# A change to a kernel

A Trainium2 kernel in raw Bass. Each change is traced through the code before it is run; then its result is given, and at the end why.

## The inputs

From the reference program:

~~~python
kernel_name = 'mk_cond_resid_d2_seqx_r2_b5b44a'
~~~

The reference program's inputs, by name, type and shape:

~~~text
x: float32 [8, 1024, 512]
cond_2048: float32 [8, 1024]
L0_cond_q_weight: float32 [512, 512]
L0_cond_k_weight: float32 [512, 512]
L0_cond_v_weight: float32 [512, 512]
L0_cond_w_weight: float32 [512, 512]
L0_cond_u_weight: float32 [512, 512]
L1_cond_W_in: float32 [2048, 512]
L1_cond_W_conv: float32 [1024, 1, 4]
L1_cond_b_conv: float32 [1024]
L1_cond_ln_g: float32 [1024]
L1_cond_ln_b: float32 [1024]
L1_cond_W_xproj: float32 [48, 1024]
L1_cond_W_dt: float32 [16, 16]
L1_cond_b_dt: float32 [16]
L1_cond_A_log: float32 [16]
L1_cond_D: float32 [1024]
L1_cond_W_out: float32 [512, 1024]
~~~

## The kernel

This version passes the check below. Parts that the changes do not touch are left out, as marked.

~~~python
from collections import deque
from contextlib import ExitStack
from itertools import count
import numpy as np
import concourse.bass as bass
from concourse import mybir
F32 = mybir.dt.float32
F32R = mybir.dt.float32r
BF16 = mybir.dt.bfloat16
ACT = mybir.ActivationFunctionType
ALU = mybir.AluOpType
AX = mybir.AxisListType
P = 128
HID = 512
HEADS = 16
DH = HID // HEADS
GH = P // DH
GROUPS = HEADS // GH
# ... lines 19 to 29 left out
UNIT = 8
HALVES = (slice(0, BANK), slice(BANK, 2 * BANK))
# ... lines 32 to 39 left out
class Plan:
# ... lines 41 to 44 left out
    def put(self, piece, signals=()):
        assert piece not in self.place, piece
        self.place[piece] = len(self.pieces)
        self.pieces.append(piece)
        for name, by in signals:
            if name not in self.sems:
                self.sems[name] = self.ctx.enter_context(self.nc.semaphore(f"{self.name}_{name}"))
                self.counts[name] = ([], [])
            at, value = self.counts[name]
            value.append((value[-1] if value else 0) + by)
            at.append(self.place[piece])
    def carry(self, name, sem, value):
        self.sems[name], self.counts[name] = sem, ([-1], [value])
    def before(self, name, piece):
        if name not in self.counts:
            return 0
        at, value = self.counts[name]
        n = bisect_left(at, self.place[piece])
        return value[n - 1] if n else 0
# ... lines 64 to 69 left out
class Waits:
    def __init__(self, engine):
        self.engine, self.met = engine, {}
    def wait_ge(self, sem, value):
        if value > 0 and value > self.met.get(sem.name, 0):
            self.met[sem.name] = value
            self.engine.wait_ge(sem, value)
LOAD_AHEAD = 8
PE_LATE = 0.2
class Order:
    ENGINES = ("PE", "ACT", "DVE", "POOL", "SP")
    def __init__(self, plan, banks, lag):
        self.plan, self.lag = plan, lag
        self.now = dict.fromkeys(self.ENGINES, 0.0)
        self.free = dict.fromkeys(range(banks), 0.0)
        self.done, self.lanes, self.step = {}, [], -1
        self.warm, self.last = None, {"DVE": deque(maxlen=12), "ACT": deque(maxlen=12)}
        self.port, self.open, self.before, self.late = {"DVE": 0.0, "POOL": 0.0}, None, None, None
# ... lines 88 to 91 left out
        for item in items:
# ... lines 93 to 97 left out
    def ready(self, item):
        at = 0.0
        for piece in item["after"]:
            if piece not in self.done:
                return None
            engine, end = self.done[piece]
# ... lines 104 to 159 left out
        self.plan.warm[piece] = m, max(seen)[1] if seen else None
        self.plan.put(piece)
        self.now["PE"] = self.free[m] = start + took
    def place(self, item, engine, start):
        plan, piece, group = self.plan, item["piece"], item["group"]
# ... lines 165 to 168 left out
        plan.put(piece, [(name.format(m=m), by) for name, by in item["signals"]])
        end = start + item["took"]
# ... lines 171 to 188 left out
def item(engine, took, piece, after=(), signals=(), take=None, group=None, give=False, lands=0.0, step=None, port=False,
         hot=False):
    return {"engine": engine, "took": took, "piece": piece, "after": after, "signals": signals, "take": take,
            "group": group, "give": give, "lands": lands, "step": step, "due": 0.0, "side": False,
            "port": port, "hot": hot}
# ... lines 194 to 199 left out
def attention_plan(plan, B, TT, NQ):
    plan.bank = {}
    order = Order(plan, 8, (0.2, 0.2))
    EXP, SIDE = (0, 1, 2, 3), (2, 3, 4, 5)
    U, n_steps = B * GROUPS, NQ * TT
# ... lines 205 to 208 left out
        out, put = lane()
# ... lines 210 to 221 left out
    def normalise_batch(b):
        out, put = lane()
        for tt in range(TT):
            s = tt % 2
            if b:
                old = ("nb_nrm", b, tt - 2) if tt > 1 else ("sb_st", b, TT - 2 + tt)
                put("SP", 0.6, ("nb_ld", b, tt), (old,), [(f"ld_xn{s}", 16)], lands=3.0)
                put("POOL", 1.3, ("nb_mul", b, tt), (("nb_ld", b, tt),), [("pool_n", 1)])
            old = ("nb_tr", b, tt - 1) if tt else ("nb_tr", b - 1, TT - 1)
            put("ACT", 0.8, ("nb_nrm", b, tt), (("nb_mul", b, tt), ("sb_r", b)) * (b > 0) + ((old,) if b or tt else ()),
                [("act_n", 1)])
            g = ("nb_tr", b, tt)
            put("PE", 0.5, g, (("nb_nrm", b, tt),), [("pe_m{m}", 1)], take=SIDE, group=g)
            put("ACT", 0.6, ("nb_ev", b, tt), (g,) + ((("pm", b * GROUPS - 1, 2 * NQ - 1, HT - 1),) if b else ()),
                [("act_m{m}", 1)], group=g, give=True)
        return out
    def make_values(b):
        out, put = lane()
        put("SP", 0.6, ("mv_row", b), (("mv_o", b - 1, TT - 1),) if b else (("nb_ev", 0, TT - 1),),
            [("ld_vrow", 16)], lands=3.0)
        first = () if b else (("pm", 0, 2 * NQ - 1, HT - 1),)
        used = tuple(("C", b * GROUPS - 2 - k, n_steps - 1) for k in range(3)) if b else ()
        used += (("sk_tr", b - 1, TT - 1),) if b else ()
        for tt in range(TT):
            g = ("mv", b, tt)
            for it in range(HT):
                put("PE", 0.88, ("mv_mm", b, tt, it), first + tuple(("nb_ev", b, t) for t in range(tt + 1)),
                    [("pe_m{m}", 1)] if it == HT - 1 else [], take=SIDE if it == 0 else None, group=g)
            put("DVE", 0.9, ("mv_o", b, tt), (("mv_mm", b, tt, HT - 1), ("mv_row", b)) + used, [("dve_v", 1), ("dve_m{m}", 1)],
                group=g, give=True)
        return out
    def skip_path(b):
        out, put = lane()
        for tt in range(TT):
            s = tt % 2
            old = ("sk_st", b, tt - 2) if tt > 1 else ("sk_st", b - 1, TT - 2 + tt)
            put("SP", 0.6, ("sk_ld", b, tt), (old,) if b or tt > 1 else (), [(f"ld_sk{s}", 16)], lands=3.0)
            g = ("sk_tr", b, tt)
            put("PE", 0.5, g, (("mv_o", b, TT - 1),), [("pe_m{m}", 1)], take=SIDE, group=g)
            old = ("sk_mm", b, tt - 1, HT - 1) if tt else ("sk_mm", b - 1, TT - 1, HT - 1)
            put("ACT", 0.6, ("sk_c", b, tt), (g,) + ((old,) if b or tt else ()), [("act_m{m}", 1)], group=g, give=True)
            g = ("sk", b, tt)
            for it in range(HT):
                put("PE", 0.88, ("sk_mm", b, tt, it), (("sk_c", b, tt), ("sw", b, 1, HT - 1)),
                    [("pe_m{m}", 1)] if it == HT - 1 else [], take=SIDE if it == 0 else None, group=g)
            put("DVE", 0.7, ("sk_o", b, tt), (("sk_mm", b, tt, HT - 1), ("sk_ld", b, tt)), [("dve_m{m}", 1)], group=g, give=True)
            put("SP", 0.6, ("sk_st", b, tt), (("sk_o", b, tt),), [(f"st_xs{s}", 16)], lands=4.0)
        return out
    def scale_weights(b, n):
        out, put = lane()
        last = ("f_mm", "sk_mm")[n]
        put("SP", 1.2, ("sw_ld", b, n), (("sw", b - 1, n, HT - 1), (last, b - 1, TT - 1, HT - 1)) if b else (),
            [(f"ld_row{n}", 16), (f"ld_wwu{n}", 16)], lands=6.0)
        for ot in range(HT):
            put("POOL", 1.3, ("sw", b, n, ot), (("sw_ld", b, n),), [("pool_w", 1)])
        return out
    def finish_batch(b):
        out, put = lane()
        for tt in range(TT):
            s = tt % 2
            old = ((kind, b, tt - 2) if tt > 1 else (kind, b - 1, TT - 2 + tt) for kind in ("f_st", "f_tr"))
            put("SP", 0.6, ("f_ld", b, tt), (("sk_st", b, tt),) + (tuple(old) if b or tt > 1 else ()), [(f"ld_xf{s}", 16)],
                lands=3.0)
            g = ("f", b, tt)
            for it in range(HT):
                put("PE", 0.88, ("f_mm", b, tt, it), (("D", (b + 1) * GROUPS - 1, NQ - 1), ("sw", b, 0, HT - 1)),
                    [("pe_m{m}", 1)] if it == HT - 1 else [], take=SIDE if it == 0 else None, group=g)
            put("DVE", 0.7, ("f_add", b, tt), (("f_mm", b, tt, HT - 1), ("f_ld", b, tt)), [("dve_m{m}", 1)], group=g, give=True)
            put("SP", 0.6, ("f_st", b, tt), (("f_add", b, tt),), [(f"st_x2{s}", 16)], lands=4.0)
            g = ("f_tr", b, tt)
            put("PE", 0.5, g, (("f_add", b, tt),), [("pe_m{m}", 1)], take=SIDE, group=g)
            old = ("f_sT", b, tt - 1) if tt else ("f_sT", b - 1, TT - 1)
            put("ACT", 0.6, ("f_c", b, tt), (g,) + ((old,) if b or tt else ()), [("act_m{m}", 1)], group=g, give=True)
            put("SP", 0.6, ("f_sT", b, tt), (("f_c", b, tt),), [("st_x2T", 16)], lands=4.0)
        return out
    def project(u):
        out, put = lane()
        put("SP", 1.2, ("wqk", u), (("pm", u - 1, 2 * NQ - 1, HT - 1),) if u else (), [("ld_wqk0", 16), ("ld_wqk1", 16)], lands=4.0)
        for k in range(2 * NQ):
            g = ("pm", u, k)
            for it in range(HT):
                put("PE", 0.88, ("pm", u, k, it), (("wqk", u),) + tuple(("nb_ev", u // GROUPS, t) for t in range(TT)),
                    [("pe_m{m}", 1)] if it == HT - 1 else [], take=SIDE if it == 0 else None, group=g)
            old = ("cat", u, k - 2) if k > 1 else ("cat", u - 1, 2 * NQ - 2 + k)
            put("ACT", 0.6, ("hi", u, k), (("pm", u, k, HT - 1),) + (((*old, 0), (*old, 1)) if u or k > 1 else ()),
                [("act_hi", 1)])
            put("DVE", 0.76, ("lo", u, k), (("hi", u, k),), [("dve_m{m}", 1)], group=g, give=True)
            for part, engine in enumerate(("SP", "ACT")):
                put(engine, 3.3, ("cat", u, k, part), (("lo", u, k),) + ((("S", u - 2, n_steps - 1, GH - 1),) if u > 1 else ()),
                    [(f"ld_hat{k}{part}", 96)], lands=3.0)
        return out
    def maxima(u):
        out, put = lane()
        for j in range(GH * n_steps):
            g = ("mx", u, j)
            _, _, qc, kc = score_tile(j, TT, NQ)
# ... lines 318 to 324 stand in the diff
        put("DVE", 0.3, ("ml", u), (("mh", u),), [("dve_m{m}", 1)], group=g, give=True)
        put("SP", 1.2, ("mst", u), (("ml", u),) + ((("S", u - 2, n_steps - 1, GH - 1),) if u > 1 else ()),
            [(f"ld_mrow{u % 2}", 32)], lands=4.0)
        return out
    def attend(u):
        out, put_ = lane()
        b, g = divmod(u, GROUPS)
        def put(t, *a, **k):
            put_(*a, **k)
            out[-1]["due"] = u * n_steps + t - 1.0
        for n in range(n_steps + 3):
            if n < n_steps:
# ... lines 337 to 340 left out
                else:
                    v = u * n_steps + n - 2
                    v -= 2 if v % TT == 0 else 0
                    last = ("N", v // n_steps, v % n_steps // TT) if v % TT == TT - 1 else None
                    old = lambda h: (("C", v // n_steps, v % n_steps), last or ("A", v // n_steps, v % n_steps, h)) if v >= 0 else ()
                for h in range(GH):
                    s = ("S", u, n, h)
                    put(n, "PE", 0.24, s, (("mst", u),) if n == 0 else (), [("pe_m{m}", 1)], take=EXP, group=s,
                        step=u * n_steps + n)
                    put(n, "ACT", 0.6, ("E", u, n, h), (s,) + old(h), [("act_m{m}", 1)], group=s, give=True)
            if 0 < n <= n_steps:
                k = n - 1
                c, kt = divmod(k, TT)
                put(n - 0.5, "PE", 1.0, ("C", u, k), tuple(("E", u, k, h) for h in range(GH)) + (("mv_o", b, TT - 1),),
                    [("pe_av", 1)], take=(6 + (u * NQ + c) % 2,) if kt == 0 else None, group=("av", u, c))
                if 0 < kt < TT - 1:
                    for h in range(GH):
                        put(n - 0.5, "POOL", 1.28, ("A", u, k, h), (("E", u, k, h),) + (
                            (("C", u, k - 1),) if kt == 1 else (("A", u, k - 1, h),)), [("pool_acc", 1)])
            if n and n % TT == 0:
                c = n // TT - 1
                g = ("N", u, c)
                put(n, "PE", 1.95, g, tuple(("A", u, c * TT + TT - 2, h) for h in range(GH)), [("pe_m{m}", 1)], take=SIDE, group=g)
# ... lines 364 to 369 left out
    for items in (normalise_batch(0), make_values(0), project(0), maxima(0)):
# ... lines 371 to 375 left out
    order.lane(whole)
    for u in range(U):
# ... lines 378 to 398 stand in the diff
    def __init__(self, nc, ctx, d, ident, ones32, B, S):
        self.d, self.ident, self.ones32 = d, ident, ones32
        self.B, self.TT, self.QC = B, S // P, min(BANK, S)
# ... lines 402 to 405 left out
        TT, QC, NQ = self.TT, self.QC, self.NQ
# ... lines 407 to 419 left out
        self.mx2 = sb("mx2", [P, GH * TT, NQ])
        self.mx = sb("mx", [P, GH * TT])
        self.mrow = sb("mrow", [GH * TT, 2, P], F32R)
# ... lines 423 to 425 left out
        self.acc = sb("acc", [P, 2, GH, QC])
# ... lines 427 to 431 left out
        self.rows = sbs("rows", [B, 3, HID])
        setup.close()
        self.qhat = sb("qhat", [P, 2, GH, S], F32R)
        self.khat = sb("khat", [P, 2, GH, S], F32R)
        self.prob = sb("prob", [P, 2 * GH, QC])
# ... lines 437 to 442 left out
        self.plan = Plan(nc, ctx, "a")
        attention_plan(self.plan, B, TT, NQ)
        self.sem = self.plan.sems
# ... lines 446 to 457 left out
    def empty(self, w, m, piece):
        for name in (f"act_m{m}", f"dve_m{m}"):
            w.wait_ge(self.sem.get(name), self.plan.before(name, piece))
# ... lines 461 to 471 left out
        plan, sem = self.plan, self.sem
        c, n = divmod(k, 2)
        s, to = u % 2, (self.qhat, self.khat)[n]
# ... lines 475 to 485 left out
        B, TT, plan, sem = self.B, self.TT, self.plan, self.sem
# ... lines 487 to 501 left out
        d, sem, w = self.d, self.sem, Waits(sp)
# ... lines 503 to 514 left out
    def sync(self, sp):
        d, sem, plan, w, TT, QC = self.d, self.sem, self.plan, Waits(sp), self.TT, self.QC
        tiles = lambda a: a.rearrange("(t p) o -> p t o", p=P)
        for p in plan.pieces:
            kind, *at = p
            if kind == "sb_row":
                b, = at
                w.wait_ge(sem["s_pool"], TT)
                w.wait_ge(sem["pool_n"], plan.before("pool_n", p))
# ... lines 524 to 541 left out
            elif kind == "mv_row":
                b, = at
                w.wait_ge(sem["dve_v"], plan.before("dve_v", p))
                if b == 0:
                    w.wait_ge(sem["s_dve"], 6)
                    sp.dma_start(d["rows"], self.rows[:, :, :]).then_inc(sem["st_rows"], 16)
                    w.wait_ge(sem["st_rows"], 16)
                sp.dma_start(self.brow[:, 1, :], d["rows"][b, 0].partition_broadcast(P)).then_inc(sem["ld_vrow"], 16)
            elif kind == "sw_ld":
                b, n = at
                w.wait_ge(sem["pool_w"], plan.before("pool_w", p))
                sp.dma_start(self.brow[:, 2 + n, :], d["rows"][b, 1 + n].partition_broadcast(P)).then_inc(
# ... lines 554 to 557 left out
            elif kind == "sk_ld":
                b, tt = at
                s = tt % 2
                w.wait_ge(sem[f"st_xs{s}"], plan.before(f"st_xs{s}", p))
# ... lines 562 to 576 left out
            elif kind == "f_st":
# ... lines 578 to 580 left out
                sp.dma_start(d["x2"][b, tt * P:(tt + 1) * P, :], self.xf[:, s, :]).then_inc(sem[f"st_x2{s}"], 16)
# ... lines 582 to 608 left out
        sem, w, B = self.sem, Waits(pe), self.B
# ... lines 610 to 627 left out
    def tensor(self, pe):
        sem, plan, w, TT, QC = self.sem, self.plan, Waits(pe), self.TT, self.QC
        ident, bank = self.ident, self.bank
        w.wait_ge(sem["s_dve"], 5)
        for p in plan.pieces:
# ... lines 633 to 708 left out
            elif kind == "mt":
                u, = at
                m = plan.bank[p]
                w.wait_ge(sem["dve_mx"], plan.after("dve_mx", ("mxr", u)))
                self.empty(w, m, p)
                pe.transpose(bank[m][0:GH * TT, 0:P], self.mx[:, :], ident[:, :]).then_inc(sem[f"pe_m{m}"], 1)
# ... lines 715 to 725 left out
            elif kind == "C":
# ... lines 727 to 732 left out
                for h in range(GH):
                    self.of_bank(w, "act", ("S", u, n, h), ("E", u, n, h))
                    of = self.acc[:, a, h, :] if kt == 0 else self.prob[:, (n % 2) * GH + h, :]
                    mm = pe.matmul(bank[6 + a][h * DH:(h + 1) * DH, 0:QC], self.value(b, kt, g)[:, h * DH:(h + 1) * DH],
                                   of, start=kt == 0, stop=kt == TT - 1)
# ... lines 738 to 753 left out
    def scalar_setup(self, act):
        sem, w = self.sem, Waits(act)
# ... lines 756 to 768 left out
        for j in range(3):
            w.wait_ge(sem["s_dve"], (3, 4, 5)[j])
            act.activation(self.rows[:, j, :], self.rows[:, j, :], ACT.Sqrt).then_inc(sem["s_act"], 1)
    def scalar(self, act):
        sem, plan, w, TT, QC, bank = self.sem, self.plan, Waits(act), self.TT, self.QC, self.bank
        w.wait_ge(sem["x_dve"], 2 * TT + 3)
        for p in plan.pieces:
# ... lines 776 to 810 left out
            elif kind == "f_c":
# ... lines 812 to 814 left out
                w.wait_ge(sem["st_x2T"], plan.before("st_x2T", p))
# ... lines 816 to 829 left out
            elif kind == "mh":
# ... lines 831 to 836 left out
                act.activation(self.mrow[:, 0, :], bank[m][0:GH * TT, 0:P], ACT.Copy, scale=-1.0).then_inc(
# ... lines 838 to 862 left out
            elif kind == "R":
# ... lines 864 to 866 left out
                w.wait_ge(sem.get("dve_norm"), plan.before("dve_norm", p))
                act.activation(self.rsum[:, :], bank[m][:, 0:QC], ACT.Copy).then_inc(sem[f"act_m{m}"], 1)
    def vector_setup(self, dve):
        sem, w, B, TT = self.sem, Waits(dve), self.B, self.TT
# ... lines 871 to 888 left out
        for j in range(3):
            w.wait_ge(sem["s_pe"], 2 + j)
            dve.tensor_scalar(self.rows[:, j, :], self.misc[(j + 1) % 2][0:B, :], EPS_DEMOD, None, ALU.add).then_inc(
                sem["s_dve"], 1)
        w.wait_ge(sem["s_act"], 10)
        dve.reciprocal(self.rows[:, :, :], self.rows[:, :, :]).then_inc(sem["x_dve"], 1)
        w.wait_ge(sem["ld_s2"], 16)
        w.wait_ge(sem["x_dve"], 2 * TT + 4)
        dve.tensor_tensor(self.rows[:, 0, :], self.rows[:, 0, :], self.s2row[:, :], ALU.mult).then_inc(sem["s_dve"], 1)
    def vector(self, dve):
        sem, plan, w, TT, QC, bank = self.sem, self.plan, Waits(dve), self.TT, self.QC, self.bank
        for p in plan.pieces:
# ... lines 901 to 956 left out
            elif kind == "mr":
                u, j = at
                m = plan.bank["mx", u, j]
                h, qt, _, c = score_tile(j, TT, self.NQ)
                self.of_bank(w, "pe", ("mx", u, j), ("mx", u, j))
                w.wait_ge(sem.get("dve_mx"), plan.before("dve_mx", p))
                dve.tensor_reduce(self.mx2[:, h * TT + qt, c:c + 1], bank[m][:, 0:QC], AX.X, ALU.max).then_inc(
                    sem[f"dve_m{m}"], 1)
            elif kind == "mxr":
# ... lines 966 to 970 left out
                dve.tensor_reduce(self.mx[:, :], self.mx2[:, :, :], AX.X, ALU.max).then_inc(sem["dve_mx"], 1)
# ... lines 972 to 994 left out
        sem, w = self.sem, Waits(pool)
# ... lines 996 to 999 left out
    def gpsimd(self, pool):
        sem, plan, w, TT = self.sem, self.plan, Waits(pool), self.TT
# ... lines 1002 to 1004 left out
        for p in plan.pieces:
# ... lines 1006 to 1019 left out
            elif kind == "A":
# ... lines 1021 to 1028 left out
                pool.tensor_tensor(self.acc[:, a, h, :], self.acc[:, a, h, :], self.prob[:, (n % 2) * GH + h, :],
                                   ALU.add).then_inc(sem["pool_acc"], 1)
LAST_ROOMS = (6,), (0, 1, 2, 3, 4, 5), (7,)
PARTS, EARLY = 4, 6
# ... lines 1033 to 1039 stand in the diff
def room_before(i, b, room, NCH, B):
    if i == NCH - 1:
        at = LAST_ROOMS[room].index(b)
# ... lines 1043 to 1047 left out
def scan_plan(plan, B, NCH, TOK):
    HB, HC = B // 2, TOK // 2
    plan.bank, plan.pace, plan.diag = {}, {}, []
# ... lines 1051 to 1054 left out
    def expand(i, some):
        done = lambda k: (("out", (i - 1) * TOK + WIDE * k + WIDE - 4),) if i else ()
        return [item("POOL", 1.27, ("ex", i, WIDE * k // HC, k % (HC // WIDE)), (("d3", i),) + done(k), [("pool_ex", 1)], port=True)
                for k in some]
    def prepare():
        out = []
        put = lambda *a, **k: out.append(item(*a, **k))
# ... lines 1062 to 1072 left out
        put("DVE", 1.0, ("g0",), tuple(("f_mm", tt, HT - 1) for tt in range(NCH)), [("dve_set", 1)])
        return out
    def outputs(tiles):
        out = []
        put = lambda *a, **k: out.append(item(*a, **k))
        for tt in tiles:
            s = tt % 2
            put("SP", 0.6, ("f_ld", tt), (("f_st", tt - 2), ("f_tr", tt - 2)) if tt > 1 else (), [(f"ld_xf{s}", 16)], lands=3.0)
# ... lines 1081 to 1091 left out
    def convolve(i, banks, halves=range(2)):
        out = []
        put = lambda *a, **k: out.append(item(*a, **k))
        read = lambda i, hb, ct: (("cm", i, hb, ct, TAPS - 1) if by_matmul(i, hb, ct) else ("tap", i, hb, ct, TAPS - 2),)
        for hb in halves:
            old = (i - 1 + hb, 1 - hb)
            was = lambda *piece: (piece,) if i or hb else ()
            turned = (("f_sT", i),) if hb else ()
            put("SP", 2.0 if i or hb else 0.1, ("lx", i, hb), was("xr", *old, CT - 1, HT - 1) + turned, [("ld_x2T", 16 * HT)],
                lands=5.0 if i or hb else 0.1)
# ... lines 1102 to 1161 left out
    def rows(i, banks):
        out = []
        put = lambda *a, **k: out.append(item(*a, **k))
        for hb in range(2):
            old = (i - 1 + hb, 1 - hb)
            was = lambda *piece: (piece,) if i or hb else ()
            for bb in range(HB + 1):
                if bb < HB:
# ... lines 1170 to 1174 left out
                    for half in range(2):
                        put("POOL", 1.27, ("a3", i, hb, bb, half), (("a2", i, hb, bb, half),) + (
                            (("sdx", i, hb, bb - 1),) if bb else was("sdx", *old, HB - 1)), [("pool_x", 1)], port=True)
# ... lines 1178 to 1180 left out
                    put("SP", 0.55, ("sdx", i, hb, bb), (("a3", i, hb, bb, 1),), [("st_dx", 16)], lands=4.0)
                if bb:
                    bb -= 1
                    put("ACT", 1.06, ("hi", i, hb, bb), (("a2", i, hb, bb, 1),) + (
                        (("shi", i, hb, bb - 2), ("lo", i, hb, bb - 2, 1)) if bb > 1 else was("shi", *old, HB - 2 + bb)),
                        [("act_hi", 1)])
                    put("ACT", 1.06, ("sq", i, hb, bb), (("a2", i, hb, bb, 1),) + was("nmul", *old), [("act_sq", 1)])
                    put("SP", 0.55, ("shi", i, hb, bb), (("hi", i, hb, bb),), [(f"st_xhi{bb % 2}", 16)], lands=4.0)
                    put("SP", 0.55, ("slo", i, hb, bb), (("lo", i, hb, bb, 1),), [(f"st_xlo{bb}", 16)], lands=4.0)
# ... lines 1190 to 1200 left out
    def gates():
        out = []
        put = lambda *a, **k: out.append(item(*a, **k))
        for b in range(B):
            was = lambda *piece: (piece,) if b else ()
            put("SP", 0.6, ("lz", b), was("zm", b - 1, 1, HT - 1), [("ld_gx0", 16)], lands=7.0)
            for half in range(2):
# ... lines 1208 to 1211 left out
                put("ACT", 0.6, ("zo", b, half), (("zm", b, half, HT - 1),) + was("sz", b - 1), [("act_m{m}", 1)], group=g, give=True)
            put("SP", 0.6, ("sz", b), (("zo", b, 1),), [("st_z", 16)], lands=4.0)
        return out
    def back():
        out = []
# ... lines 1217 to 1229 stand in the diff
                ("yo", 2): (("xr", i, 1, CT - 1, HT - 1),)}
        def gate_rows(b):
            had = room_before(i, b, room, NCH, B)
            put("SP", 0.6, ("fg", i, b, room), (("gm", *had, 1, HT - 1, room),) if had else (("zm", B - 1, 1, HT - 1),), [(f"ld_gx{room}", 16)], lands=7.0)
        for n in range(len(batches) + 1):
            if n < len(batches):
                b = batches[n]
                had = room_before(i, b, room, NCH, B)
                was = lambda kind, *at, end=None: ((kind, *had, *at, room) + (() if end is None else (end,)),) if had else ()
                if not final and n == 0:
                    gate_rows(b)
                if not final:
                    for half in range(2):
                        g = ("gm", i, b, half, room)
                        for it in range(HT):
                            put("PE", 0.88, ("gm", i, b, half, it, room), (("fg", i, b, room),),
                                [("pe_m{m}", 1)] if it == HT - 1 else [], take=banks if it == 0 else None, group=g)
# ... lines 1247 to 1257 stand in the diff
                for half in range(2):
                    put("POOL", 1.27, ("fs", i, b, room, half), (("fy", i, b, room, half), gate), [(f"pool_y{room}", 1)],
                        port=True)
            if not final and n == 0 and len(batches) > 1:
                gate_rows(batches[1])
            if n:
# ... lines 1264 to 1270 stand in the diff
                    g = ("yt", i, b, half, room)
                    put("PE", 0.45, g, (("fs", i, b, room, 1),), [("pe_m{m}", 1)], take=banks, group=g)
                    put("ACT", 0.6, ("yo", i, b, half, room), (g,) + (was("om", CT - 1) or once.get(("yo", room), ())),
                        [("act_m{m}", 1)], group=g, give=True)
                g = ("om", i, b, room)
                for ct in range(CT):
                    put("PE", 0.88, ("om", i, b, ct, room), (("yo", i, b, ct // 4, room),),
# ... lines 1278 to 1284 stand in the diff
        def put(t, engine, took, piece, after, signals, **k):
            out.append(item(engine, took, piece, after, signals, **k))
            out[-1]["due"] = t - 3.0
        def load(n):
            i = n * UNIT // TOK
            rows = tuple((kind, i, hb, bb) for kind in ("shi", "slo") for hb in range(2) for bb in range(HB))
            put(n * UNIT - 12.0, "SP", 2.2, ("lu", n), (rows if n * UNIT % TOK == 0 else ()) + (
                (("x", (n - 1) * UNIT - 2),) if n > 1 else (("rest",),)), [(f"ld_sx{n % 2}", 64)], lands=5.0)
            out[-1]["due"], out[-1]["side"] = n * UNIT - LOAD_AHEAD, True
        def x_of(t):
            put(t - 3.0, "PE", 0.45, ("x", t), (("lu", t // UNIT),) + ((("q", t - 1),) if t else ()), [("pe_xps", 1)], hot=True)
# ... lines 1296 to 1298 left out
        for t in range(last):
# ... lines 1300 to 1305 left out
            if t % 4 == 3:
                n, slot = t // UNIT, t % UNIT // 4
# ... lines 1308 to 1312 left out
                if slot:
                    put(t, "ACT", 0.6, ("ysb", n), (("out", t - 3),) + ((("sty", n - 2),) if n > 1 else ()), [("act_m{m}", 1)],
                        group=("y", n), give=True)
                    put(t, "SP", 2.3, ("sty", n), (("ysb", n),), [(f"st_y{n % 2}", 64)], lands=4.0)
                    out[-1]["due"], out[-1]["side"] = t + 3.0, True
            n = (t + 2) // UNIT + 2
            if (t + 2) % UNIT == UNIT - 1 and n < last // UNIT:
# ... lines 1320 to 1348 left out
    for room, some in enumerate(LAST_ROOMS):
# ... lines 1350 to 1352 left out
class Scan:
    def __init__(self, nc, ctx, d, ident, B, S, first):
        self.d, self.ident, self.B, self.first = d, ident, B, first
        self.TOK = P
        self.NCH, self.HB, self.HC = S // P, B // 2, P // 2
        TOK, HB, HC = self.TOK, self.HB, self.HC
# ... lines 1359 to 1394 left out
        self.dx = sb("dx", [P, DIN])
# ... lines 1396 to 1405 left out
        self.sx = sb("sx", [P, 2, UNIT // 2, BANK], F32R)
# ... lines 1407 to 1419 left out
        self.room = (
            {"y": y_t[:, :], "dx": dx_t[:, :], "sg": sg[:, :], "ygT": ygT[:, :, :], "x2": x2_t[:, :],
             "x2T": x2T_t[:, :, :]},
            {"y": xhi[:, 0, :], "dx": self.dx[:, :], "ygT": xhi[:, 1, :].rearrange("p (a q) -> p a q", a=CT),
             "x2": cv[:, 0:HID]},
            {"y": xr[:, 0:DIN], "dx": sg[:, :], "ygT": self.x2T[:, 0:2, :, :].rearrange("p a b q -> p (a b) q"),
             "x2": cv[:, HID:2 * HID]})
        self.gate = [self.xn[:, b, :] if b < HB else flat(self.xc[:, 2 * (b - HB):2 * (b - HB) + 2, :, :]) for b in range(B)]
        self.plan = Plan(nc, ctx, "s")
# ... lines 1429 to 1431 left out
        self.sem = self.plan.sems
# ... lines 1433 to 1438 left out
    def empty(self, w, m, piece):
        for name in (f"act_m{m}", f"dve_m{m}"):
            w.wait_ge(self.sem.get(name), self.plan.before(name, piece))
        place = self.plan.place
        for p in self.plan.given.get(m, ()):
            if p[0] == "silu" and place[p] < place[piece]:
                w.wait_ge(self.sem["act_silu"], self.plan.after("act_silu", p))
# ... lines 1446 to 1453 stand in the diff
        if by_matmul(i, hb, ct):
            self.of_bank(w, "pe", ("cm", i, hb, ct), ("cm", i, hb, ct, TAPS - 1))
# ... lines 1456 to 1461 left out
    def dve_signals(self, p):
        kind, at = p[0], p[1:]
        banks = {"oo": ("om", *at), "pjo": ("pj", *at)}
        return (f"dve_m{self.plan.bank[banks[kind]]}",) if kind == "oo" else ({
# ... lines 1466 to 1469 left out
        plan = self.first.plan
        for name in plan.counts:
            w.wait_ge(self.first.sem[name], plan.total(name))
    def sync(self, sp):
        d, sem, plan, w, B, TOK, HB = self.d, self.sem, self.plan, Waits(sp), self.B, self.TOK, self.HB
# ... lines 1475 to 1488 left out
        for p in plan.pieces:
# ... lines 1490 to 1503 left out
            elif kind == "sdx":
                i, hb, bb = at
                w.wait_ge(sem["pool_x"], plan.after("pool_x", ("a3", i, hb, bb, 1)))
                sp.dma_start(d["dx"][hb * HB + bb, i * TOK:(i + 1) * TOK, :], self.dx[:, :]).then_inc(sem["st_dx"], 16)
# ... lines 1508 to 1517 left out
            elif kind == "lu":
                n, = at
                i, s, t0 = n * UNIT // TOK, n % 2, n * UNIT
# ... lines 1521 to 1524 left out
                if n > 1:
                    w.wait_ge(sem["pe_xps"], plan.after("pe_xps", ("x", (n - 1) * UNIT - 2)))
                else:
                    w.wait_ge(sem["dve_set"], plan.after("dve_set", ("rest",)))
                for j in range(4):
                    part, half = divmod(j, 2)
                    sp.dma_start(self.sx[32 * j:32 * j + 2 * B, s, :, :].bitcast(F32),
                                 d["xhl"][:, :, t0:t0 + UNIT, half * BANK:(half + 1) * BANK].rearrange(
                                     "h b (w u) c -> u (h b) w c", u=2)[part].bitcast(F32)).then_inc(sem[f"ld_sx{s}"], 16)
            elif kind == "sty":
# ... lines 1535 to 1537 left out
                for u in range(2):
                    for half in range(2):
                        j = 2 * u + half
                        sp.dma_start(d["y"][:, n * UNIT:(n + 1) * UNIT, half * BANK:(half + 1) * BANK].rearrange(
# ... lines 1542 to 1549 left out
            elif kind == "sz":
                b, = at
                for half in range(2):
                    self.of_bank(w, "act", ("zm", b, half), ("zo", b, half))
                sp.dma_start(d["z"][b], self.room[0]["sg"]).then_inc(sem["st_z"], 16)
            elif kind == "bz":
# ... lines 1556 to 1566 stand in the diff
                if tt > 1:
                    w.wait_ge(sem[f"st_x2{s}"], plan.after(f"st_x2{s}", ("f_st", tt - 2)))
                    self.of_bank(w, "pe", ("f_tr", tt - 2), ("f_tr", tt - 2))
                sp.dma_start(self.first.xf[:, s, :], d["xs"][B - 1, tt * P:(tt + 1) * P, :]).then_inc(sem[f"ld_xf{s}"], 16)
            elif kind == "f_st":
# ... lines 1572 to 1574 left out
                sp.dma_start(d["x2"][B - 1, tt * P:(tt + 1) * P, :], self.first.xf[:, s, :]).then_inc(sem[f"st_x2{s}"], 16)
# ... lines 1576 to 1584 left out
            elif kind == "fg":
                i, b, rm = at
                had = room_before(i, b, rm, self.NCH, B)
                last = ("gm", *had, 1, rm) if had else ("zm", B - 1, 1)
                self.of_bank(w, "pe", last, (*last[:-1], HT - 1, rm) if had else (*last, HT - 1))
                sp.dma_start(self.room[rm]["x2T"][:, :, :], d["x2T"][:, b, i * TOK:(i + 1) * TOK].rearrange(
# ... lines 1591 to 1597 stand in the diff
                if rm == 1 and not had:
# ... lines 1599 to 1609 stand in the diff
                if had:
                    self.of_bank(w, "pe", ("yt", *had, 1, rm), ("yt", *had, 1, rm))
                elif rm == 1:
                    for bb in (HB - 2, HB - 1):
                        w.wait_ge(sem[f"st_xhi{bb % 2}"], plan.after(f"st_xhi{bb % 2}", ("shi", i, 1, bb)))
                    w.wait_ge(sem["pool_lo"], plan.after("pool_lo", ("lo", i, 1, HB - 1, 1)))
# ... lines 1616 to 1637 stand in the diff
        sem, plan, w, B, TOK, HB = self.sem, self.plan, Waits(pe), self.B, self.TOK, self.HB
        bank, ident = self.bank, self.ident
        self.begin(w)
        w.wait_ge(sem["ld_win"], 16)
        for p in plan.pieces:
# ... lines 1643 to 1732 left out
            elif kind == "x":
# ... lines 1734 to 1739 left out
                for j in range(4):
                    part, half = divmod(j, 2)
                    of = slice(32 * j, 32 * (j + 1))
# ... lines 1743 to 1799 left out
    def scalar(self, act):
        sem, plan, w, B, HB, TOK = self.sem, self.plan, Waits(act), self.B, self.HB, self.TOK
# ... lines 1802 to 1805 left out
        for p in plan.pieces:
# ... lines 1807 to 1820 left out
            elif kind == "f_c":
# ... lines 1822 to 1824 left out
                w.wait_ge(sem["st_x2T"], plan.before("st_x2T", p))
# ... lines 1826 to 1866 left out
            elif kind == "silu":
# ... lines 1868 to 1871 left out
                of = self.cv[:, ct % 2, :, :]
                if by_matmul(i, hb, ct):
                    of = bank[plan.bank["cm", i, hb, ct]][:, :].rearrange("p (b q) -> p b q", b=HB)
# ... lines 1875 to 1890 left out
            elif kind == "sv":
                i, hb, bb = at
                w.wait_ge(sem["dve_bn"], plan.after("dve_bn", ("mu", i, hb)))
                w.wait_ge(sem["act_sq"], plan.before("act_sq", p))
# ... lines 1895 to 1908 left out
            elif kind == "hi":
                i, hb, bb = at
                w.wait_ge(sem["pool_x"], plan.after("pool_x", ("a2", i, hb, bb, 1)))
                w.wait_ge(sem[f"st_xhi{bb % 2}"], plan.before(f"st_xhi{bb % 2}", p))
# ... lines 1913 to 1916 left out
            elif kind == "sq":
# ... lines 1918 to 1920 left out
                w.wait_ge(sem["act_sq"], plan.before("act_sq", p))
# ... lines 1922 to 1927 left out
            elif kind == "pa":
# ... lines 1929 to 1931 left out
                w.wait_ge(sem.get("dve_par"), plan.before("dve_par", p))
# ... lines 1933 to 1936 left out
            elif kind == "ysb":
                n, = at
                m = n % 2
                w.wait_ge(sem["pe_y"], plan.after("pe_y", ("out", (n + 1) * UNIT - 4)))
                if n > 1:
                    w.wait_ge(sem[f"st_y{m}"], plan.after(f"st_y{m}", ("sty", n - 2)))
# ... lines 1943 to 1954 left out
            elif kind == "zo":
# ... lines 1956 to 1958 left out
                if b:
                    w.wait_ge(sem["st_z"], plan.after("st_z", ("sz", b - 1)))
# ... lines 1961 to 1973 left out
    def vector(self, dve):
        sem, plan, w, TOK, HB = self.sem, self.plan, Waits(dve), self.TOK, self.HB
# ... lines 1976 to 1980 left out
        for p in plan.pieces:
# ... lines 1982 to 2035 left out
            elif kind == "tap":
# ... lines 2037 to 2039 left out
                w.wait_ge(sem["dve_tap"], plan.before("dve_tap", p))
# ... lines 2041 to 2140 left out
            elif kind == "oo":
# ... lines 2142 to 2144 left out
                w.wait_ge(sem[f"ld_x2{rm}"], plan.after(f"ld_x2{rm}", ("fx", i, b, rm)))
                x2 = self.room[rm]["x2"]
                dve.tensor_tensor(x2[:, :], bank[m][:, :], x2[:, :], ALU.add).then_inc(sem[f"dve_m{m}"], 1)
    def gpsimd(self, pool):
        sem, plan, w, HB = self.sem, self.plan, Waits(pool), self.HB
# ... lines 2150 to 2152 left out
        for p in plan.pieces:
# ... lines 2154 to 2179 left out
            elif kind == "a3":
# ... lines 2181 to 2183 left out
                w.wait_ge(sem["st_dx"], plan.before("st_dx", p))
                self.pace(w, p)
                pool.tensor_tensor(self.dx[:, part], self.xn[:, bb, part], self.affine[:, 2, part], ALU.mult).then_inc(
# ... lines 2187 to 2196 left out
            elif kind == "fy":
                i, b, rm, half = at
                y, part = self.room[rm]["y"], HALVES[half]
                w.wait_ge(sem[f"ld_y{rm}"], plan.after(f"ld_y{rm}", ("fdy", i, b, rm)))
                w.wait_ge(sem[f"ld_dx{rm}"], plan.after(f"ld_dx{rm}", ("fdx", i, b, rm)))
                self.pace(w, p)
                pool.tensor_tensor(y[:, part], y[:, part], self.room[rm]["dx"][:, part], ALU.add).then_inc(
                    sem[f"pool_y{rm}"], 1)
            elif kind == "fs":
                i, b, rm, half = at
                y, part, final = self.room[rm]["y"], HALVES[half], i == self.NCH - 1
                gate = self.gate[b] if final else self.room[rm]["sg"]
                if final:
                    w.wait_ge(sem["ld_z"], plan.after("ld_z", ("bz", b)))
                else:
                    self.of_bank(w, "act", ("gm", i, b, half, rm), ("go", i, b, half, rm))
                w.wait_ge(sem[f"pool_y{rm}"], plan.after(f"pool_y{rm}", ("fy", i, b, rm, half)))
                self.pace(w, p)
                pool.tensor_tensor(y[:, part], y[:, part], gate[:, part], ALU.mult).then_inc(sem[f"pool_y{rm}"], 1)
def program(nc, d, dims):
    B, S = dims["B"], dims["S"]
    ctx = ExitStack()
    with ctx:
# ... lines 2220 to 2224 left out
        with nc.Block() as block:
            @block.tensor
            def _(pe):
# ... lines 2228 to 2232 left out
            def _(act):
# ... lines 2234 to 2237 left out
            def _(dve):
# ... lines 2239 to 2243 left out
            def _(pool):
# ... lines 2245 to 2253 left out
            def _(sp):
# ... lines 2255 to 2266 left out
    B, S = x.shape[:2]
# ... lines 2268 to 2292 left out
~~~

## The check

Each version is built for the chip and then run in the instruction-level simulator with its race detector on. The run must end, and the outputs must be finite and agree with the reference within bounds. A version can fail by a data race, a semaphore race, a deadlock, NaN or inf, wrong values, a read of memory that it has not written, or a refusal by the build. The simulator fills memory that was never written with NaN and refuses most reads of bytes that still belong to an earlier tile.

## Change 1, to the kernel above

~~~diff
--- before.py
+++ after.py
@@ -318,7 +318,7 @@
             put("PE", 0.24, g, tuple(("cat", u, k, part) for k in (2 * qc, 2 * kc + 1) for part in range(2)),
                 [("pe_m{m}", 1)], take=SIDE, group=g)
             put("DVE", 0.69, ("mr", u, j), (g,), [("dve_m{m}", 1)], group=g, give=True)
-        put("DVE", 0.15, ("mxr", u), (("mr", u, GH * n_steps - 1),) + ((("mt", u - 1),) if u else ()), [("dve_mx", 1)])
+        put("DVE", 1.9, ("mxr", u), (("mr", u, GH * n_steps - 1),) + ((("mt", u - 1),) if u else ()), [("dve_mx", 1)])
         g = ("mt", u)
         put("PE", 0.2, g, (("mxr", u),), [("pe_m{m}", 1)], take=SIDE, group=g)
         put("ACT", 0.3, ("mh", u), (g,) + ((("mst", u - 1),) if u else ()), [("act_mh", 1)])
@@ -378,21 +378,21 @@
         b, g = divmod(u, GROUPS)
         side = lambda items, first, last: order.lane(items, u * n_steps + first * n_steps, u * n_steps + last * n_steps)
         if u + 1 < U:
-            side(project(u + 1), -0.1, 0.15)
-            side(maxima(u + 1), 0.07, 0.87)
+            side(project(u + 1), -0.15, 0.15)
+            side(maxima(u + 1), 0.1, 0.89)
         if g == 0:
-            side(finish_batch(b - 1), 0.1, 1.4) if b else side(scale_weights(0, 1), 0.1, 0.9)
+            side(finish_batch(b - 1), 0.1, 1.6) if b else side(scale_weights(0, 1), 0.1, 0.9)
         if g == 0 and b + 1 < B:
             side(statistics(b + 1), 0.2, 1.6)
         if g == 1:
-            side(skip_path(b), 0.45, 1.85)
-            side(scale_weights(b, 0), 0.4, 0.9)
+            side(skip_path(b), 0.45, 1.7)
+            side(scale_weights(b, 0), 0.3, 0.9)
         if g == GROUPS - 2 and b + 1 < B:
-            side(normalise_batch(b + 1), 0.25, 0.8)
+            side(normalise_batch(b + 1), 0.1, 0.8)
         if g == GROUPS - 1 and b + 1 < B:
             side(scale_weights(b + 1, 1), 0.0, 0.5)
         if g == GROUPS - 1 and b + 1 < B:
-            side(make_values(b + 1), -0.05, 1.0)
+            side(make_values(b + 1), -0.05, 0.9)
     order.run()
     assert not order.lanes
 class Attention:
@@ -1033,7 +1033,7 @@
 def last_rows(b, TOK):
     h, some = divmod(b, 8 // PARTS)
     n = TOK // PARTS
-    return [(slice(n * k, n * k + n), PARTS * some + k, slice(n * h, n * h + n)) for k in range(PARTS)]
+    return range(PARTS * some, PARTS * (some + 1)), slice(n * h, n * h + n)
 PACE_LATE = 24
 def by_matmul(i, hb, ct):
     return ct in ((2,5) if i == 1 else ())
@@ -1217,13 +1217,12 @@
         i = NCH - 1
         for b in range(B):
             free = ("pj", i, 1, HB - 1, 1) if b >= HB else ("slo", i, 1, b)
-            out.append(item("SP", 1.1, ("bz", b), (free, ("sz", B - 1)), [("ld_z", 16 * PARTS)], lands=5.0))
+            out.append(item("SP", 1.1, ("bz", b), (free, ("sz", B - 1)) + ((("bz", b - 1),) if b else ()), [("ld_z", 16)], lands=5.0))
         return out
     def finish(i, banks, room, batches):
         out = []
         put = lambda *a, **k: out.append(item(*a, **k))
         batches, final = list(batches), i == NCH - 1
-        parts = PARTS if final else 1
         once = {("fdx", 1): (("sdx", i, 1, HB - 1),), ("fdy", 1): (("shi", i, 1, HB - 2), ("shi", i, 1, HB - 1), ("lo", i, 1, HB - 1, 1)),
                 ("fx", 1): (("silu", i, 1, CT - 1),), ("fdx", 2): (("fs", i - 1, B - 1, 0, 1),),
                 ("fdy", 2): (("tap", i, 1, CT - 1, TAPS - 2), ("cv", i, 1, CT - 1)), ("fx", 2): (("silu", i, 1, CT - 1),),
@@ -1247,11 +1246,11 @@
                         put("ACT", 0.6, ("go", i, b, half, room), (("gm", i, b, half, HT - 1, room),) + (was("fs", end=1) or (("sz", B - 1),)),
                             [("act_m{m}", 1)], group=g, give=True)
                 gate = ("bz", b) if final else ("go", i, b, 1, room)
-                put("SP", 0.6, ("fdx", i, b, room), tuple(("sdx", i, c // HB, c % HB) for c in ([c for _, c, _ in last_rows(b, TOK)] if final else (b,))) + (
-                    was("fy", end=1) or once.get(("fdx", room), ())), [(f"ld_dx{room}", 16 * parts)], lands=4.0)
+                put("SP", 0.6, ("fdx", i, b, room), tuple(("sdx", i, c // HB, c % HB) for c in (last_rows(b, TOK)[0] if final else (b,))) + (
+                    was("fy", end=1) or once.get(("fdx", room), ())), [(f"ld_dx{room}", 16)], lands=4.0)
                 put("SP", 0.6, ("fdy", i, b, room), tuple(
-                    ("sty", (i * TOK + (last_rows(b, TOK)[0][2].stop if final else TOK)) // UNIT - k) for k in (1, 2)) + (
-                    was("yt", 1) or once.get(("fdy", room), ())), [(f"ld_y{room}", 16 * parts)], lands=5.0)
+                    ("sty", (i * TOK + (last_rows(b, TOK)[1].stop if final else TOK)) // UNIT - k) for k in (1, 2)) + (
+                    was("yt", 1) or once.get(("fdy", room), ())), [(f"ld_y{room}", 16)], lands=5.0)
                 for half in range(2):
                     put("POOL", 1.27, ("fy", i, b, room, half), (("fdx", i, b, room), ("fdy", i, b, room)),
                         [(f"pool_y{room}", 1)], port=True)
@@ -1264,7 +1263,7 @@
                 b = batches[n - 1]
                 had = room_before(i, b, room, NCH, B)
                 was = lambda kind, *at: ((kind, *had, *at, room),) if had else ()
-                put("SP", 0.6, ("fx", i, b, room), was("ost") or once.get(("fx", room), ()), [(f"ld_x2{room}", 16 * parts)], lands=4.5)
+                put("SP", 0.6, ("fx", i, b, room), was("ost") or once.get(("fx", room), ()), [(f"ld_x2{room}", 16)], lands=4.5)
                 if not final and n + 1 < len(batches):
                     gate_rows(batches[n + 1])
                 for half in range(2):
@@ -1278,7 +1277,7 @@
                         [("pe_m{m}", 1)] if ct == CT - 1 else [], take=banks if ct == 0 else None, group=g)
                 put("DVE", 0.7, ("oo", i, b, room), (("om", i, b, CT - 1, room), ("fx", i, b, room)),
                     [("dve_m{m}", 1)], group=g, give=True)
-                put("SP", 0.6, ("ost", i, b, room), (("oo", i, b, room),), [(f"st_out{room}", 16 * parts)], lands=4.0)
+                put("SP", 0.6, ("ost", i, b, room), (("oo", i, b, room),), [(f"st_out{room}", 16)], lands=4.0)
         return out
     def steps():
         out = []
@@ -1446,8 +1445,9 @@
     def rows_of(self, i, b):
         TOK = self.TOK
         if i < self.NCH - 1:
-            return [(slice(0, P), b, slice(i * TOK, (i + 1) * TOK))]
-        return [(rows, c, slice(i * TOK + some.start, i * TOK + some.stop)) for rows, c, some in last_rows(b, TOK)]
+            return range(b, b + 1), slice(i * TOK, (i + 1) * TOK)
+        of, some = last_rows(b, TOK)
+        return of, slice(i * TOK + some.start, i * TOK + some.stop)
     def diag_of(self, i, hb, ct):
         return self.plan.diag.index((i, hb, ct)) % 2
     def convolved(self, w, i, hb, ct):
@@ -1556,11 +1556,12 @@
                 b, = at
                 i = self.NCH - 1
                 w.wait_ge(sem["st_z"], plan.total("st_z"))
+                w.wait_ge(sem["ld_z"], plan.before("ld_z", p))
                 self.of_bank(w, "pe", ("pj", i, 1, HB - 1), ("pj", i, 1, HB - 1, 1))
                 if b < HB:
                     w.wait_ge(sem[f"st_xlo{b}"], plan.after(f"st_xlo{b}", ("slo", i, 1, b)))
-                for rows, c, some in last_rows(b, TOK):
-                    sp.dma_start(self.gate[b][rows], d["z"][c, some, :]).then_inc(sem["ld_z"], 16)
+                of, some = last_rows(b, TOK)
+                sp.dma_start(self.gate[b], d["z"][of.start:of.stop, some, :]).then_inc(sem["ld_z"], 16)
             elif kind == "f_ld":
                 tt, = at
                 s = tt % 2
@@ -1591,7 +1592,8 @@
                     "(t p) q -> p t q", p=P)).then_inc(sem[f"ld_gx{rm}"], 16)
             elif kind == "fdx":
                 i, b, rm = at
-                for _, c, _ in self.rows_of(i, b):
+                of, some = self.rows_of(i, b)
+                for c in of:
                     w.wait_ge(sem["st_dx"], plan.after("st_dx", ("sdx", i, c // HB, c % HB)))
                 w.wait_ge(sem.get(f"pool_y{rm}"), plan.before(f"pool_y{rm}", p))
                 had = room_before(i, b, rm, self.NCH, B)
@@ -1599,11 +1601,10 @@
                     w.wait_ge(sem["st_dx"], plan.after("st_dx", ("sdx", i, 1, HB - 1)))
                 if rm == 2 and not had:
                     w.wait_ge(sem["pool_y0"], plan.after("pool_y0", ("fs", i - 1, B - 1, 0, 1)))
-                for rows, c, some in self.rows_of(i, b):
-                    sp.dma_start(self.room[rm]["dx"][rows], d["dx"][c, some, :]).then_inc(sem[f"ld_dx{rm}"], 16)
+                sp.dma_start(self.room[rm]["dx"], d["dx"][of.start:of.stop, some, :]).then_inc(sem[f"ld_dx{rm}"], 16)
             elif kind == "fdy":
                 i, b, rm = at
-                end = self.rows_of(i, b)[0][2].stop // UNIT
+                end = self.rows_of(i, b)[1].stop // UNIT
                 for n in (end - 2, end - 1):
                     w.wait_ge(sem[f"st_y{n % 2}"], plan.after(f"st_y{n % 2}", ("sty", n)))
                 had = room_before(i, b, rm, self.NCH, B)
@@ -1616,22 +1617,22 @@
                 elif rm == 2:
                     w.wait_ge(sem["dve_tap"], plan.after("dve_tap", ("tap", i, 1, CT - 1, TAPS - 2)))
                     w.wait_ge(sem["act_halo"], plan.after("act_halo", ("cv", i, 1, CT - 1)))
-                for rows, c, some in self.rows_of(i, b):
-                    sp.dma_start(self.room[rm]["y"][rows], d["y"][c, some, :]).then_inc(sem[f"ld_y{rm}"], 16)
+                of, some = self.rows_of(i, b)
+                sp.dma_start(self.room[rm]["y"], d["y"][of.start:of.stop, some, :]).then_inc(sem[f"ld_y{rm}"], 16)
             elif kind == "fx":
                 i, b, rm = at
                 w.wait_ge(sem[f"st_out{rm}"], plan.before(f"st_out{rm}", p))
-                if any(c == B - 1 for _, c, _ in self.rows_of(i, b)):
+                if B - 1 in self.rows_of(i, b)[0]:
                     w.wait_ge(sem[f"st_x2{i % 2}"], plan.after(f"st_x2{i % 2}", ("f_st", i)))
                 if rm:
                     w.wait_ge(sem["act_silu"], plan.after("act_silu", ("silu", i, 1, CT - 1)))
-                for rows, c, some in self.rows_of(i, b):
-                    sp.dma_start(self.room[rm]["x2"][rows], d["x2"][c, some, :]).then_inc(sem[f"ld_x2{rm}"], 16)
+                of, some = self.rows_of(i, b)
+                sp.dma_start(self.room[rm]["x2"], d["x2"][of.start:of.stop, some, :]).then_inc(sem[f"ld_x2{rm}"], 16)
             elif kind == "ost":
                 i, b, rm = at
                 self.of_bank(w, "dve", ("om", i, b, rm), ("oo", i, b, rm))
-                for rows, c, some in self.rows_of(i, b):
-                    sp.dma_start(d["out"][c, some, :], self.room[rm]["x2"][rows]).then_inc(sem[f"st_out{rm}"], 16)
+                of, some = self.rows_of(i, b)
+                sp.dma_start(d["out"][of.start:of.stop, some, :], self.room[rm]["x2"]).then_inc(sem[f"st_out{rm}"], 16)
         for rm in range(len(LAST_ROOMS)):
             w.wait_ge(sem[f"st_out{rm}"], plan.total(f"st_out{rm}"))
     def tensor(self, pe):
~~~

### Trace

1. Hunks in order.
 - `mxr` cost goes from 0.15 to 1.9 in the attention schedule model. Only placement is affected (DVE, semaphore `dve_mx`).
 - Lane windows move for `project`, `maxima`, `finish_batch`, `skip_path`, `scale_weights(b, 0)`, `normalise_batch` and `make_values`. This reorders pieces on the SIDE banks 2 to 5.
 - `last_rows` now returns (range of batches, slice of tokens).
 - `bz` gains an `after` on `("bz", b - 1)`, and its signal is 16 instead of 64.
 - `parts` goes. `fdx`, `fdy`, `fx` and `ost` now signal 16.
 - `rows_of` returns the pair.
 - The emitters of `bz`, `fdx`, `fdy`, `fx` and `ost` issue one DMA each. `bz` also waits on its own `ld_z`.

2. Index equivalence. `LAST_ROOMS` holds 0 to 7, so B = 8, HB = 4, and TOK = 128 with PARTS = 4 gives n = 32.
 - b = 0: `divmod(0, 2)` = (0, 0). Old: partitions 0-31 from batch 0, 32-63 from batch 1, up to 96-127 from batch 3, tokens 0-31. New: `range(0, 4)`, `slice(0, 32)`. Walking [4, 32, c] in order puts row 32k + j on batch k, token j, which is the same map.
 - b = 3: (1, 1) gives batches 4-7, tokens 32-63.
 - b = 7: (3, 1) gives batches 4-7, tokens 96-127.
 All eight tiles cover the 8 x 128 rows once each. Non-final tiles give `range(b, b + 1)` and 128 tokens, so one batch as before. No value moves.

3. Operand shapes. Does `sp.dma_start(self.room[rm]["dx"], d["dx"][of.start:of.stop, some, :])` stand up with a [128, DIN] SBUF side against a [4, 32, DIN] or [1, 128, DIN] DRAM side? The element counts agree: 128·DIN on both. The flattened order agrees by step 2. On the SBUF side the partition is still dim 0, stepping one row, so the Trainium skill's warning about SBUF DMA patterns that step partitions in a later dim does not bite; the extra dim lies in DRAM. Its DMA page lets software pick the engine count from both sides' slowest non-size-1 dims: a DRAM dim of 4 against 128 partitions would give 4 engines, and the completion increment still totals 16. That costs speed. Whether the builder demands equal rank is not stated. The Bass example that stores `result[:]`, a tensor of at least two dims, into `output[i, :]` points to a match by element count. This stays a residual doubt, not a finding.

4. Semaphore totals against signals.
 - `fdx`: one DMA with 16 on `ld_dx{room}`, signal 16. The consumer `fy` waits `plan.after("ld_dx{rm}", ...)`, so the first final tile of a room adds 16 where it added 64.
 - `fdy`, `fx` and `ost` likewise: 16 against 16.
 - The tail wait `plan.total(f"st_out{rm}")` is computed from the same counts.
 - `bz`: 16 per tile, so eight tiles reach 128. `fs` waits `plan.after("ld_z", ("bz", b))` = 16(b + 1).
 Every consumer takes its number from the plan, and no printed literal of 64 remains on these semaphores. Counts close.

5. Can `ld_z` be met by the wrong DMA? The new line `w.wait_ge(sem["ld_z"], plan.before("ld_z", p))` gives 0 for b = 0 (skipped by `value > 0`), 16 for b = 1, 112 for b = 7. The plan's `after` on `("bz", b - 1)` makes the pieces enter in increasing b. So at most one `ld_z` transfer is in flight, and 16(b + 1) means tile b has landed. Could SP stall forever? The earlier transfer is already issued and needs no engine, so it completes. This is stricter than the code it replaces.

6. The other streams in flight on one semaphore.
 - `fdx` waits `plan.before(f"pool_y{rm}", p)`, so the previous `fy` of that room, and thus its load, is over.
 - `fx` waits `plan.before(f"st_out{rm}", p)`, after the previous `oo`, which waited on `ld_x2`.
 - `fdy` with `had` waits on `yt` of that room, which follows `fs`.
 - `ost` of a room follows `oo` after `fx`, which waited on the earlier store.
 One in flight per semaphore in each case.

7. Waits around the merged reads. A single DMA now reads four batches at once, so all four producers must be waited on first. In `fdx` the loop `for c in of:` waits `sdx` for each c, before the DMA. In `fdy`, b = 0: `self.rows_of(i, b)[1].stop // UNIT` = 16i + 4, so `sty` 16i + 2 and 16i + 3 are waited, one on each `st_y` parity; `sty` covers all batches. In `fx`, `B - 1 in self.rows_of(i, b)[0]` is true for range 4-8, false for 0-4, matching the old `any`. The loops run the name `of` over a range, not over PE slices, and nothing in these branches shadows it before the DMA.

8. Leftover users. Plan-side uses are `last_rows(b, TOK)[0]` for batches and `[1].stop` for tokens, both consistent with the new pair. No printed text still reads `[2]`, unpacks triples or names `parts`. Other calls could lie in omitted lines and are not assumed.

9. Buffer reuse for `bz`. `self.gate[b]` is `self.xn[:, b, :]` or a flattened `xc` pair, [128, DIN]. The waits on `pj` and `st_xlo{b}` remain ahead of the DMA, and `st_z` total still covers the DRAM read.

10. Schedule shifts: could an earlier window break a hazard held only by time? `project(u + 1)` at -0.15: `wqk` names the last `pm` of the previous unit, and `cat` names `("S", u - 2, ...)`. `scale_weights(b, 0)` at 0.3 now overlaps `finish_batch(b - 1)` running to 1.6, but `sw_ld` names `(last, b - 1, TT - 1, HT - 1)`, here `f_mm`, so the weights are not overwritten early. `ready` returns None until every such piece is done. The SP wait belonging to that `f_mm` lies in omitted lines.

11. `normalise_batch(b + 1)` at 0.1 now overlaps the tail of `project` to 0.15. Could `nb_tr` hold SIDE banks that `pm` needs? `nb_ev` waits on the last `pm` through its `after`. The lane lists `nb_ev` right after its `nb_tr`, so if a lane is taken in list order only one of four SIDE banks is held and `pm` proceeds. Lane dispatch is omitted; no printed line shows a cycle.

12. `mxr` at 1.9: the emitted `tensor_reduce` is unchanged; the waits on `dve_mx` follow plan positions. `skip_path` and `make_values` get only earlier ends, with their `after` tuples intact.

13. Weighing: indices, counts and orderings agree, and the new `ld_z` wait removes an ambiguity. The riskiest new access is the one-DMA `bz` into `self.gate[b]`, which should be closed by `plan.before("ld_z", p)` and the in-order 32k + j map. The remaining risks are a shape rule in the builder and an order-dependent hazard in omitted lines. The expectation is a pass.

Verdict before the run: it passes the check (chance of passing: 79 in 100).

### Result

The version passed the check.

## Why change 1 passed

A near version failed with a semaphore race:

~~~text
SemaphoreRace: Pool (I-59190) waits for semaphore $237 s_ld_z >= 16, which can be met by SP (I-63994) (incremented it to 16) and also by SP (I-64085) (incremented it to 96): on hardware the wait may pass after either.
~~~

From that version to this one:

~~~diff
--- before.py
+++ after.py
@@ -1218,5 +1218,5 @@
         for b in range(B):
             free = ("pj", i, 1, HB - 1, 1) if b >= HB else ("slo", i, 1, b)
-            out.append(item("SP", 1.1, ("bz", b), (free, ("sz", B - 1)), [("ld_z", 16)], lands=5.0))
+            out.append(item("SP", 1.1, ("bz", b), (free, ("sz", B - 1)) + ((("bz", b - 1),) if b else ()), [("ld_z", 16)], lands=5.0))
         return out
     def finish(i, banks, room, batches):
@@ -1557,4 +1557,5 @@
                 i = self.NCH - 1
                 w.wait_ge(sem["st_z"], plan.total("st_z"))
+                w.wait_ge(sem["ld_z"], plan.before("ld_z", p))
                 self.of_bank(w, "pe", ("pj", i, 1, HB - 1), ("pj", i, 1, HB - 1, 1))
                 if b < HB:
~~~

The likeliest break is the gate load `bz`. All eight tiles increment one semaphore, `ld_z`, by 16 each, and Pool's `fs` waits `plan.after("ld_z", ("bz", b))`. That number names a tile only if each later transfer's increment is ordered after the increments the wait counts, or after the wait itself.

SP now emits `w.wait_ge(sem["ld_z"], plan.before("ld_z", p))` before each `bz` DMA: 0 for the first, 16 for the second, 112 for the last if placed in order. One transfer is in flight at a time, so 16 can come only from the first. The plan edge `("bz", b - 1)` keeps the pieces in increasing b and models the delay; the emitted wait is the protection.

The near version lacks both lines. Its message shows this: Pool's wait for 16 could be met by I-63994, or by I-64085, whose increment to 96 is the sixth (96 / 16). The rule comes from the message, and the DMA page agrees: completion is not FIFO per issuing engine, and two DMAs in flight on one semaphore can fill each other's count.

The kernel before the change also issued `bz` without this wait, at 64 per tile; the printed lines do not show what protected it.

The other loads wait on their previous consumers, and the 32k + j row map is unchanged.

On a chip. No chip run of this version is shown, and a pass in the simulator leaves that open.

The trace in hindsight. The forecast was right. Step 5 decided it: it asked whether a wrong DMA could meet `ld_z` and closed that with the SP wait. Recounted: 16 and 112 before tiles 1 and 7, 128 in all; tile 7 covers batches 4-7, tokens 96-127; `sty` 16i + 2 and 16i + 3; k = 4. The result settles the doubt of step 3 for this builder: the [4, 32, DIN] side against 128 partitions is accepted. It also ends the doubts of steps 10 and 11 for this schedule in the simulator. Step 11 rested on omitted lane dispatch, and step 10 on an omitted SP wait.

To carry over. When several DMAs in flight increment one semaphore and a consumer waits for an intermediate count, check that each new DMA is ordered after the earlier count, as by a wait on the issuing engine, or after the consumer's wait; an order in a plan or on a queue does not order completions.
